# A change to a kernel

A Trainium2 kernel in raw Bass. Each change is traced through the code before it is run; then its result is given, and at the end why.

## The inputs

From the reference program:

~~~python
kernel_name = 'mk_conv_preact_d4_conv_nchw1024_r2_3c9fa2'
~~~

The reference program's inputs, by name, type and shape:

~~~text
x: float32 [8, 512, 32, 32]
L0_conv_conv_w: float32 [512, 537]
L0_conv_conv_b: float32 [512]
L1_conv_in_proj_w: float32 [1536, 512]
L1_conv_in_proj_b: float32 [1536]
L1_conv_dw_w: float32 [512, 1, 3]
L1_conv_dw_b: float32 [512]
L1_conv_dbc_w: float32 [34, 512]
L1_conv_dbc_b: float32 [34]
L1_conv_A_log: float32 [2, 8]
L1_conv_Dparam: float32 [2]
L1_conv_mobius: float32 [2, 4]
L1_conv_out_proj_w: float32 [512, 512]
L1_conv_out_proj_b: float32 [512]
L2_conv_weight: float32 [512, 512]
L2_conv_bias: float32 [512, 1]
L3_conv_weight: float32 [512, 512]
L3_conv_bias: float32 [512, 1]
~~~

## The kernel

This version passes the check below. Parts that the changes do not touch are left out, as marked.

~~~python
from contextlib import ExitStack
import numpy as np
import concourse.bass as bass
from concourse import mybir
F32, F16, I32 = mybir.dt.float32, mybir.dt.float16, mybir.dt.int32
ALU, ACT, AX = mybir.AluOpType, mybir.ActivationFunctionType, mybir.AxisListType
P = 128
B, C, H, W = 8, 512, 32, 32
N = H * W
KC = C // P
HALF = 512
NT = N // P
S, HEADS = 8, 2
DH = C // HEADS
J = 1 + 2 * S
ROW = DH + J
# ... lines 17 to 22 left out
EPS = 1e-5
# ... lines 24 to 70 left out
    before = (j[None, :] - (N - P) < v[:, None]).astype(np.float32)
    n = np.arange(N)
    return at, np.concatenate(cols, axis=1), before, np.stack([line[n % W], line[n // W]])
def build(nc, d):
    at, packed, before_np, _ = constants()
    with ExitStack() as ctx:
        def sb(name, shape, dt=F32):
            return ctx.enter_context(nc.sbuf_tensor(name, shape, dt))
        def sem(name):
            return ctx.enter_context(nc.semaphore(name))
        w_hi = {"L0": sb("w0_hi", [P, KC, C], F16), "in": sb("win_hi", [P, KC, 3 * C], F16),
                "L2": sb("w2_hi", [P, KC, C], F16), "L3": sb("w3_hi", [P, KC, C], F16)}
        w_lo = {"L0": sb("w0_lo", [P, KC, C], F16), "in": sb("win_lo", [P, KC, 3 * C], F16),
                "L2": sb("w2_lo", [P, KC, C], F16), "L3": sb("w3_lo", [P, KC, C], F16)}
# ... lines 85 to 88 left out
        def const(name):
            o, n = at[name]
            return cst[:, o:o + n]
        ident, upto, after, same8, after8 = map(const, ("ident", "upto", "after", "same8", "after8"))
        x = sb("x", [P, KC, N])
        x_next = sb("x_next", [P, KC, N])
        even = sb("even", [P, KC * N + 16])
        odd = sb("odd", [P, KC * N])
        gate = sb("gate", [P, KC, N])
        res = sb("res", [P, KC, N])
        rows = sb("rows", [P, HEADS * NT * ROW])
        work = sb("work", [P, 2 * N])
        work2 = sb("work2", [P, 7 * DH])
        arg8 = sb("arg8", [P, NT * T8, S])
        mvc = sb("mvc", [P, NT, T8, S])
        mv = sb("mv", [P, 2, NT, G])
        mv8 = sb("mv8", [P, NT, T8])
# ... lines 106 to 113 stand in the diff
        deq8 = sb("deq8", [P, HEADS, T8])
        amat = sb("amat", [P, HEADS, S])
        gdiag = sb("gdiag", [P, 2, NT])
# ... lines 117 to 123 left out
        yscan = even[:, 0:KC * N].rearrange("p (h c d) -> p h c d", h=HEADS, c=NT)
        rows4 = rows[:, :].rearrange("p (h t r) -> p h t r", h=HEADS, t=NT)
# ... lines 126 to 132 left out
        xn = x_next[:, :, :].rearrange("p k n -> p (k n)")
        pfac, qfac, pT, qT = (xn[:, a * N:(a + 1) * N] for a in range(4))
        mmat = work[:, 0:N]
        diag = work[:, N:2 * N]
        normed = work[:, :].rearrange("p (b n) -> p b n", b=2)
        tmp = work2[:, 0:3 * HALF].rearrange("p (b n) -> p b n", b=3)
# ... lines 139 to 151 stand in the diff
        d_y = [nc.dram_tensor(f"d_y{h}", (N, DH), F32, kind="Internal").ap() for h in range(HEADS)]
        B0, BIN, BCONV, BOUT, BL2, BL3, TAP, WMAX, SCL, INV = 0, 4, 16, 20, 24, 28, 32, 44, 48, 52
# ... lines 154 to 181 stand in the diff
        stage = {"L0": flat(x)[:, 0:KC * C], "L2": flat(x)[:, KC * C:2 * KC * C],
                 "L3": xn[:, 0:KC * C],
                 "in0": flat(gate), "in1": flat(res)[:, 0:2 * C]}
        in_stage = [flat(gate)[:, 0:3 * C], flat(gate)[:, 3 * C:6 * C], flat(res)[:, 0:3 * C], flat(res)[:, 3 * C:6 * C]] \
# ... lines 186 to 193 left out
        before = odd[:, 0:2 * N - P]
# ... lines 195 to 200 left out
        def _(eng):
            eng.dma_start(cst[:, :], d["cst"]).then_inc(s["cst_in"], 16)
            for name, k, v in wchunks:
                src, n = wsrc[name]
# ... lines 205 to 224 left out
            for k in range(KC):
                eng.dma_start(x_next[:, k, :], d["x"][0, k * P:(k + 1) * P, :]).then_inc(s["x_in"], 16)
            def image(i, last):
                wait(eng, "gram_ev", i, NT)
                wait(eng, "gram_pad", i, 5)
                eng.dma_start(d_gram.rearrange("t p w -> p t w"), gram).then_inc(s["gram_out"], 16)
                wait(eng, "gram_out", i, 16)
# ... lines 232 to 243 stand in the diff
                        eng.dma_start(x_next[:, k, :], d["x"][bass.ds(i + 1, 1), k * P:(k + 1) * P, :].rearrange("a p n -> (a p) n")).then_inc(s["x_in"], 16)
                for k in range(KC):
                    wait(eng, "res_added", i, 29 + k)
                    eng.dma_start(d["out"][bass.ds(i, 1), k * P:(k + 1) * P, :].rearrange("a p n -> (a p) n"), x[:, k, :]).then_inc(s["x_out"], 16)
            with eng.Fori(0, B - 1) as i:
                image(i, False)
            image(B - 1, True)
# ... lines 251 to 257 stand in the diff
            eng.wait_ge(s["zeros"], 1)
# ... lines 259 to 266 stand in the diff
                    wait(eng, "x_out", i, 0)
# ... lines 268 to 286 stand in the diff
                wait(eng, "row_ready", i, 1)
                wait(eng, "tok_ev", i, KC)
                eng.nop(nofuse=True)
# ... lines 290 to 323 stand in the diff
            eng.wait_ge(s["a_in"], 64)
            eng.wait_ge(s["par_in"], 16 * 14)
            act(amat[:, :, :].rearrange("p h s -> p (h s)"), mob[:, 8:24], ACT.Exp).then_inc(s["a_exp"], 1)
# ... lines 327 to 329 left out
            for n, (name, k, v) in enumerate(wchunks):
                act(w_hi[name][:, k, :], v, ACT.Copy, scale=par[:, SCL + WI[name]:SCL + WI[name] + 1]).then_inc(s["w_stage"], 1)
            for r in range(3):
                act(w_corr[32 * r:32 * r + 32, :], corr_stage[32 * r:32 * r + 32, :], ACT.Copy, scale=par[32 * r:32 * r + 32, SCL:SCL + 1]).then_inc(s["w_stage"], 1)
            eng.wait_ge(s["p_abcd"], 3)
            act(mob[:, 20:22], mob[:, 18:20], ACT.Sqrt).then_inc(s["p_sqrt"], 1)
            def hi(i, g, k, src):
# ... lines 337 to 351 stand in the diff
                wait(eng, "res_added", i, max(u - 2, 0))
                bank = bank_of[base + u % 8]
                act(tmp[:, u % 3, :], ps[bank][:, :], func, bias=par[:, bias + o:bias + o + 1],
                    scale=inv).then_inc(s["gemm_evac"], 1)
            def inv(name):
                return par[:, INV + WI[name]:INV + WI[name] + 1]
            def evac_unit(i, q):
                o3, half = divmod(q, 2)
                part, o = divmod(o3, KC)
                wait(eng, "gemm_done", i, 8 + q + 1)
                c = slice(half * HALF, (half + 1) * HALF)
                if part == 0:
                    if half == 0 and o >= 2:
                        wait(eng, "conv_mac", i, 3 * (o - 1))
                    dst = conv_in[:, o % 2, 1 + half * HALF:1 + (half + 1) * HALF]
                else:
                    dst = (gate, res)[part - 1][:, o, c]
                col = BIN + (0, 8, 4)[part] + o
                act(dst, ps[bank_of[8 + q]][:, :], ACT.Silu, bias=par[:, col:col + 1], scale=inv("in")).then_inc(s["gemm_evac"], 1)
# ... lines 371 to 379 stand in the diff
                    wait(eng, "gram_rb", i, half + 1)
# ... lines 381 to 395 stand in the diff
                    if q in (3, 5, 7):
                        conv_silu(i, (q - 3) // 2)
                fill = iter(range(8, 24))
                def filler(n):
                    for _ in range(n):
                        evac_unit(i, next(fill))
                tok_evac(i, 0)
                filler(1)
                conv_silu(i, 3)
                tok_evac(i, 1)
# ... lines 406 to 418 stand in the diff
                        scale=par[32 * h:32 * h + 8, 60:61]).then_inc(s["fac_gam"], 1)
# ... lines 420 to 426 stand in the diff
                            scale=const("keep")[:, h:h + 1]).then_inc(s["fac_ptq"], 1)
# ... lines 428 to 451 stand in the diff
            def tok_evac(i, k):
                wait(eng, "tok_mm", i, k + 1)
                for half in range(2):
# ... lines 455 to 462 stand in the diff
            eng.memset(par[:, WMAX:WMAX + 4], 0.0).then_inc(s["w_max"], 1)
            eng.wait_ge(s["cst_in"], 16)
# ... lines 465 to 549 left out
            for h in range(HEADS):
                for t in range(NT):
# ... lines 552 to 556 left out
                    TT(scr[2], scr[0], scr[1], ALU.add).then_inc(s["p_score"], 1)
                    eng.wait_ge(s["p_score"], c + 3)
                    eng.tensor_reduce(md8[:, 48 + t:49 + t], scr[2], AX.X, ALU.add).then_inc(s["p_score"], 1)
                    c += 4
                eng.wait_ge(s["p_score"], c)
                ins = eng.tensor_copy(rank[:, h, :], md8[:, 48:56])
                if h == 0:
                    ins.then_inc(s["p_score"], 1)
                    c += 1
# ... lines 566 to 617 stand in the diff
                                             ALU.mult, ALU.add, gdiag[:, 0, t:t + 1]).then_inc(s["gram_d"], 1)
                wait(eng, "gram_sqrt", i, 1)
                TS(gdiag[:, 1, :], gdiag[:, 1, :], 1e-12, None, ALU.max).then_inc(s["gram_r"], 1)
# ... lines 621 to 623 left out
                wait(eng, "yt_mm", i, 0)
# ... lines 625 to 627 left out
                for t in range(NT):
                    a, z = (64 if t == 0 else 0), (WIN - 64 if t == NT - 1 else WIN)
                    STT(gram[:, t, 2 + a:2 + z], gram_ps(t)[:, a:z], gdiag[:, 0, t:t + 1],
                        rnorm[:, t * P + a:t * P + z], ALU.mult, ALU.mult).then_inc(s["gram_ev"], 1)
                wait(eng, "gram_in", i, 16 * NT)
                TT(corr3[:, :, :, 0:TAPS], corr_tok.unsqueeze(2).broadcast_to([P, NT, 3, TAPS]),
                   const("inside").rearrange("p (t k) -> p t k", t=NT).unsqueeze(2).broadcast_to([P, NT, 3, TAPS]),
                   ALU.mult).then_inc(s["corr_msk"], 1)
# ... lines 636 to 642 stand in the diff
                    wait(eng, "conv_pad", i, 1)
                    if k >= 2:
                        wait(eng, "tok_mm", i, k - 1)
                    src, dst = conv_in[:, k % 2, :], conv_out[:, k % 2, :]
                    w = [par[:, TAP + 3 * k + j:TAP + 3 * k + j + 1] for j in range(3)]
                    TS(dst, src[:, 1:N + 1], w[1], par[:, BCONV + k:BCONV + k + 1], ALU.mult, ALU.add).then_inc(s["conv_mac"], 1)
                    wait(eng, "conv_mac", i, 3 * k + 1)
                    STT(dst, src[:, 0:N], w[0], dst, ALU.mult, ALU.add).then_inc(s["conv_mac"], 1)
# ... lines 651 to 654 left out
                for h in range(HEADS):
                    ins = TT(rows4[:, h, :, DH:ROW], ps[0][:, 0:NT * HEADS * J].rearrange("p (t h j) -> p h t j", t=NT, h=HEADS)[:, h],
# ... lines 657 to 680 left out
                for h in range(HEADS):
                    ins = TT(rows4[:, h, :, DH + 1:DH + 1 + S], rows4[:, h, :, DH + 1:DH + 1 + S],
                             rows4[:, h, :, DH].unsqueeze(2).broadcast_to([P, NT, S]), ALU.mult)
                ins.then_inc(s["row_ready"], 1)
                for h in range(HEADS):
                    scan_vec(i, h)
                for k in range(KC):
                    wait(eng, "yt_mm", i, k + 1)
# ... lines 689 to 702 stand in the diff
                right = const("right").rearrange("p (h g) -> p h g", h=HEADS)[:, h]
                TT(mv[:, 0], dtg, left.unsqueeze(1).broadcast_to([P, NT, G]), ALU.mult).then_inc(s["fac_mv"], 1)
                TT(mv[:, 1], dtg, right.unsqueeze(1).broadcast_to([P, NT, G]), ALU.mult).then_inc(s["fac_mv"], 1)
                TT(mv8[:, :, :], dt.unsqueeze(2).broadcast_to([P, NT, T8]),
                   const("within8").unsqueeze(1).broadcast_to([P, NT, T8]), ALU.mult).then_inc(s["fac_mv"], 1)
                TT(mvc[:, :, :, :], cst_c.unsqueeze(2).broadcast_to([P, NT, T8, S]),
                   const("eq8").unsqueeze(1).unsqueeze(3).broadcast_to([P, NT, T8, S]), ALU.mult).then_inc(s["fac_mv"], 1)
# ... lines 710 to 729 left out
                eng.tensor_reduce(md8[:, :], arg8[:, :, :], AX.X, ALU.add).then_inc(s["fac_8"], 1)
# ... lines 731 to 736 left out
                for c in range(NT - 1):
                    wait(eng, "dh_mm", i, 4 * h + c // 2 + 1)
                    inc = ps[dh_bank(c)][hp, (c % 2) * DH:(c % 2 + 1) * DH]
                    if c == 0:
                        eng.tensor_copy(hst[hp, 0, :], inc).then_inc(s["h_st"], 1)
                    else:
                        wait(eng, "h_st", i, 7 * h + c)
                        STT(hst[hp, c, :], hst[hp, c - 1, :], gam[hp, c:c + 1], inc, ALU.mult, ALU.add).then_inc(s["h_st"], 1)
                wait(eng, "fac_diag", i, h + 1)
                for half in range(2):
# ... lines 747 to 754 stand in the diff
                return eng.matmul(out, lhsT, rhs, start=start, stop=stop, skip_group_check=True, **kw)
            eng.wait_ge(s["cst_in"], 16)
            eng.wait_ge(s["w_max"], 1 + 2 * (len(wchunks) + 1))
            eng.transpose(ps[7][0:4, 0:P], par[:, WMAX:WMAX + 4], ident).then_inc(s["w_maxt"], 1)
            eng.wait_ge(s["w_maxr"], 2)
            mm(ps[7][:, 0:4], const("ones")[0:4, :], par[0:4, WMAX:WMAX + 4], True, True).then_inc(s["w_maxb"], 1)
            eng.wait_ge(s["p_rank"], 1)
# ... lines 762 to 768 stand in the diff
                a = ((w_hi[wname], his), (w_hi[wname], los), (w_lo[wname], his))
                for n, (w, v) in enumerate(a):
                    ins = mm(ps[bank][:, :], w[:, k, oc], v[:, k, c], start and n == 0, stop and n == 2)
# ... lines 772 to 795 stand in the diff
                    for k in range(KC):
                        for n, (l, r) in enumerate(((even_hi, even_hi), (even_hi, even_lo), (even_lo, even_hi))):
                            ins = mm(gram_ps(t)[:, a:z], l[:, k, tok], r[:, k, win], k == 0 and n == 0, k == KC - 1 and n == 2)
                    ins.then_inc(s["gram_mm"], 1)
                def main(u):
                    half, o = divmod(u, KC)
                    for k in range(KC):
                        passes("L0", even_hi, even_lo, o, half, k, bank_of[u], k == 0, False)
                def corr_part(u):
                    half, o = divmod(u, KC)
                    mm(ps[bank_of[u]][:, :], w_corr[0:96, o * P:(o + 1) * P], corr[0:96, half * HALF:(half + 1) * HALF],
                       False, True).then_inc(s["gemm_done"], 1)
                main(0)
                main(1)
                wait(eng, "gram_rd", i, 1)
                for half in range(2):
                    wait(eng, "gram_row", i, half)
                    mm(ps[7][:, :], const("ones"), rdiag[:, 4 * half:4 * half + 4, :].rearrange("p t k -> p (t k)"),
# ... lines 814 to 841 stand in the diff
                    part, o = divmod(o3, KC)
                    col = (0, 2, 1)[part] * KC + o
                    return passes("in", odd_hi, odd_lo, col, half, k, bank_of[8 + q], k == 0, k == KC - 1)
                def in_unit(q):
                    free_bank(i, 8 + q)
                    for k in range(KC):
                        ins = in_part(q, k)
                    ins.then_inc(s["gemm_done"], 1)
# ... lines 850 to 853 left out
                def filler(n):
                    for _ in range(n):
                        in_unit(next(fill))
                def tokens(k):
# ... lines 858 to 862 left out
                    for t in range(NT):
                        lhsT = conv_out[:, k % 2, t * P:(t + 1) * P]
                        ins = mm(ps[0][:, t * HEADS * J:(t + 1) * HEADS * J], lhsT, w_dbc[:, k, :],
# ... lines 866 to 868 left out
                    for t in range(NT):
                        ins = eng.transpose(ps[tok_banks[k % 2][t // 4]][:, (t % 4) * P:(t % 4 + 1) * P],
# ... lines 871 to 876 left out
                for h in range(HEADS):
# ... lines 878 to 887 left out
                    mm(b7[:, 2 * P:2 * P + 64].rearrange("p (c t) -> p c t", c=NT), after8, mv8[:, :, :], True, True)
                    mm(b7[0:40, 320:328], const("ones")[:, 0:40], r[:, :, DH], True, True).then_inc(s["fac_mm"], 1)
                    if h == 0:
                        wait(eng, "sp_z", i, 2)
                    else:
# ... lines 893 to 899 stand in the diff
                        wait(eng, "y_ev", i, 4)
                        wait(eng, "h_st", i, 7)
                    for a, f in enumerate((pfac, qfac)):
                        wait(eng, "fac_pq", i, 2 * h + a + 1)
                        for c in range(NT):
                            ins = eng.transpose(ps[3 + 2 * a + c // 4][:, (c % 4) * P:(c % 4 + 1) * P],
# ... lines 906 to 908 left out
                    for half in range(2):
                        wait(eng, "fac_ptq", i, 4 * h + (3 if half == 0 else 4))
                        for c in range(4 * half, 4 * half + 4):
                            ins = mm(ps[3 + half][:, (c % 4) * P:(c % 4 + 1) * P], pT[:, c * P:(c + 1) * P],
                                     qT[:, c * P:(c + 1) * P], True, True)
                        ins.then_inc(s["mm_m"], 1)
                    far = FAR_GROUP[h] * S
                    for c in range(NT - 1):
                        if c >= 4 and c % 2 == 0:
                            wait(eng, "h_st", i, 7 * h + c - 2)
                        ins = mm(ps[dh_bank(c)][32 * h:32 * h + 8, (c % 2) * DH:(c % 2 + 1) * DH],
# ... lines 920 to 927 stand in the diff
                        if j >= 2:
                            wait(eng, "y_ev", i, 4 * h + j - 1)
                        out = ps[3 + j % 2][:, (c % 2) * DH:(c % 2 + 1) * DH]
                        ins = mm(out, mmat[:, c * P:(c + 1) * P], r[:, c, 0:DH], True, c == 0)
                        if c > 0:
                            wait(eng, "h_st", i, 7 * h + c)
# ... lines 934 to 948 stand in the diff
                    half, o = divmod(u, KC)
                    return mm(ps[bank_of[32 + u]][:, :], w_out[:, k, o * P:(o + 1) * P],
                              gate[:, k, half * HALF:(half + 1) * HALF], k == 0, k == KC - 1)
                def split_part(stg, u, k):
# ... lines 953 to 972 stand in the diff
    from concourse.bass_utils import run_bass_kernel_spmd as run
    g = {k: np.asarray(v) for k, v in inputs.items()}
    _, packed, before, grid = constants()
# ... lines 976 to 1004 left out
~~~

## The check

Each version is built for the chip and then run in the instruction-level simulator with its race detector on. The run must end, and the outputs must be finite and agree with the reference within bounds. A version can fail by a data race, a semaphore race, a deadlock, NaN or inf, wrong values, a read of memory that it has not written, or a refusal by the build. The simulator fills memory that was never written with NaN and refuses most reads of bytes that still belong to an earlier tile.

## Change 1, to the kernel above

~~~diff
--- before.py
+++ after.py
@@ -106,8 +106,8 @@
         md8 = sb("md8", [P, NT * T8])
         gam = sb("gam", [P, NT])
         sm = sb("sm", [P, 8, 16])
-        bn = sb("bn", [P, 2, 2, 6])
-        st = sb("st", [P, 2, 8])
+        bn = sb("bn", [P, KC, 2, 6])
+        st = sb("st", [P, KC, 8])
         par = sb("par", [P, 64])
         corr = sb("corr", [P, 2 * HALF], F16)
         rank = sb("rank", [P, HEADS, NT], I32)
@@ -139,13 +139,13 @@
         hst = work2[:, :].rearrange("p (c d) -> p c d", c=7)
         bdbc_sb = sb("bdbc_sb", [P, HEADS * J])
         ps = [ctx.enter_context(nc.psum_tensor(f"bank{i}", [P, HALF], F32)) for i in range(8)]
-        gn_ps = [ps[7][:, 4 * a:4 * a + 2] for a in range(2)]
+        gn_ps = ps[7][:, 0:2]
         gram_ps = lambda t: ps[t // 2][:, (t % 2) * WIN:(t % 2 + 1) * WIN]
         tok_banks = ((4, 5), (6, 3))
-        yt_banks = ((3, 4), (5, 6))
+        yt_banks = ((3, 4), (5, 6), (3, 4), (3, 4))
         dh_bank = lambda c: 5 + (c // 2) % 2
-        bank_of = ([4, 5, 6, 0, 1, 2, 4, 5] + [0, 1, 2, 3, 6, 4, 5, 0] + [1, 2] * 8
-                   + [0, 1, 2, 3, 4, 5, 6, 0] + [1, 2, 3, 4, 5, 6, 0, 1] + [2, 3, 4, 5, 6, 0, 1, 2])
+        bank_of = ([4, 5, 6, 0, 1, 2, 3, 4] + [0, 1, 2, 3, 6, 4, 5, 0] + [1, 2] * 8
+                   + [0, 1, 2, 5, 6, 3, 4, 0] + [1, 2, 3, 4, 5, 6, 0, 1] + [2, 3, 4, 5, 6, 0, 1, 2])
         bank_free = [max([p + 1 for p in range(n) if bank_of[p] == bank_of[n]], default=0) for n in range(56)]
         d_gram = nc.dram_tensor("d_gram", (NT, P, PITCH), F32, kind="Internal").ap()
         d_scan = [nc.dram_tensor(f"d_scan{h}", (N, ROW), F32, kind="Internal").ap() for h in range(HEADS)]
@@ -154,28 +154,30 @@
         WI = {"L0": 0, "in": 1, "L2": 2, "L3": 3}
         names = """w_in w_stage w_done w_max w_maxt w_maxr w_maxb w_scl w_corrz par_in cst_in
             p_abcd p_sqrt p_score p_rank a_in a_exp
-            x_in x_out gn_raw gn_stat gn_sum gn_var gn_neg gn_rstd gn_bias gn_hi gn_split
+            x_in x_out gn_raw gn_stat gn_sum gn_got gn_var gn_neg gn_rstd gn_bias gn_hi gn_split
             gram_mm gram_d gram_sqrt gram_r gram_rd gram_rb gram_row gram_ev gram_pad gram_out gram_in corr_msk corr_t corr_cp corr_lo
             gemm_done gemm_evac res_added
-            conv_pad conv_mac conv_act tok_mm tok_ev dbc_mm sp_z sp_dve sp_act row_ready scattered scanrows
-            fac_mv fac_mm fac_arg fac_exp fac_gam fac_pq fac_8 fac_diag fac_tp fac_ptq mm_m m_ev dh_mm h_st y_mm y_ev y_out y_in
+            conv_pad conv_mac conv_act tok_mm tok_ev dbc_mm sp_z sp_dve sp_act row_ready scattered0 scattered1 scanrows0 scanrows1
+            fac_mv fac_mm fac_arg fac_exp fac_gam fac_pq fac_8 fac_diag fac_tp fac_ptq mm_m m_ev dh_mm h_st y_mm y_ev y_out0 y_out1 y_in0 y_in1
             yt_mm y_gate y_res silu2 zeros""".split()
         s = {n: sem(n) for n in names}
-        per = dict(x_in=16 * KC, x_out=16 * KC, gn_raw=48, gn_stat=16, gn_sum=16, gn_var=32, gn_neg=16, gn_rstd=16,
+        per = dict(x_in=16 * KC, x_out=16 * KC, gn_raw=48, gn_stat=16, gn_sum=16, gn_got=16, gn_var=16, gn_neg=16, gn_rstd=16,
                    gn_bias=16, gn_hi=16, gn_split=32,
                    gram_mm=NT, gram_d=NT, gram_sqrt=1, gram_r=2, gram_rd=1, gram_rb=2, gram_row=2, gram_ev=NT,
                    gram_pad=5, gram_out=16, gram_in=16 * NT, corr_msk=1, corr_t=2, corr_cp=2, corr_lo=2,
                    gemm_done=56, gemm_evac=56, res_added=32,
                    conv_pad=1, conv_mac=3 * KC, conv_act=KC, tok_mm=KC, tok_ev=KC, dbc_mm=1, sp_z=2,
-                   sp_dve=10, sp_act=2, row_ready=1, scattered=16 * HEADS * NT, scanrows=16 * HEADS,
+                   sp_dve=10, sp_act=2, row_ready=1, scattered0=16 * NT, scattered1=16 * NT, scanrows0=16, scanrows1=16,
                    fac_mv=8, fac_mm=2 * HEADS, fac_arg=3 * HEADS, fac_exp=3 * HEADS, fac_gam=HEADS, fac_pq=2 * HEADS,
                    fac_8=5 * HEADS, fac_diag=HEADS, fac_tp=4 * HEADS, fac_ptq=4 * HEADS, mm_m=2 * HEADS,
                    m_ev=2 * HEADS, dh_mm=4 * HEADS, h_st=7 * HEADS, y_mm=4 * HEADS, y_ev=4 * HEADS,
-                   y_out=16 * HEADS, y_in=16 * HEADS * NT, yt_mm=KC, y_gate=KC, y_res=KC, silu2=8)
+                   y_out0=16, y_out1=16, y_in0=16 * NT, y_in1=16 * NT, yt_mm=KC, y_gate=KC, y_res=KC, silu2=8)
         primed = {"x_out": 16}
         def wait(eng, name, i, n):
             if n or name in primed:
                 eng.wait_ge(s[name], i * per[name] + n + primed.get(name, 0))
+        def gn_split_n(g, k):
+            return 8 * g + 2 * k + 2
         block = ctx.enter_context(nc.Block())
         wsrc = {"L0": (d["w0t"], C), "in": (d["wint"], 3 * C), "L2": (d["w2t"], C), "L3": (d["w3t"], C)}
         flat = lambda t: t[:, :, :].rearrange("p k n -> p (k n)")
@@ -232,12 +234,12 @@
                 for t in range(NT):
                     band = bass.AP(d_gram.tensor, d_gram.offset + t * P * PITCH, [[PITCH + 1, P], [W, 5], [1, 5]])
                     eng.dma_start(corr_tok[:, t, :].rearrange("p (r c) -> p r c", r=5), band).then_inc(s["gram_in"], 16)
-                wait(eng, "scattered", i, 16 * HEADS * NT)
                 for h in range(HEADS):
-                    eng.dma_start(rows4[:, h], d_scan[h].rearrange("(c p) r -> p c r", p=P)).then_inc(s["scanrows"], 16)
+                    wait(eng, f"scattered{h}", i, 16 * NT)
+                    eng.dma_start(rows4[:, h], d_scan[h].rearrange("(c p) r -> p c r", p=P)).then_inc(s[f"scanrows{h}"], 16)
                 for h in range(HEADS):
                     wait(eng, "y_ev", i, 4 * (h + 1))
-                    eng.dma_start(d_y[h].rearrange("(c p) r -> p c r", p=P), yscan[:, h]).then_inc(s["y_out"], 16)
+                    eng.dma_start(d_y[h].rearrange("(c p) r -> p c r", p=P), yscan[:, h]).then_inc(s[f"y_out{h}"], 16)
                 if not last:
                     wait(eng, "y_mm", i, 4 * HEADS)
                     for k in range(KC):
@@ -251,7 +253,7 @@
             eng.wait_ge(s["x_out"], B * per["x_out"] + primed["x_out"])
         @block.gpsimd
         def _(eng):
-            halfexp = st[:, :, 7:8]
+            minus_half = st[:, :, 7:8]
             eng.sem_inc(s["x_out"], primed["x_out"])
             eng.memset(corr_stage, 0.0).then_inc(s["w_corrz"], 1)
             eng.memset(st[:, :, :], -0.5).then_inc(s["zeros"], 1)
@@ -259,8 +261,8 @@
             eng.wait_ge(s["p_rank"], 1)
             def rstd(i, g, k):
                 q = 4 * g + k
-                wait(eng, "gn_var", i, 2 * q + 2)
-                eng.tensor_tensor(st[:, k % 2, 4:5], st[:, k % 2, 3:4], halfexp[:, k % 2, :], ALU.pow).then_inc(s["gn_rstd"], 1)
+                wait(eng, "gn_var", i, q + 1)
+                eng.tensor_tensor(st[:, k, 4:5], st[:, k, 3:4], minus_half[:, k, :], ALU.pow).then_inc(s["gn_rstd"], 1)
             def add(i, u, src, base):
                 half, o = divmod(u % 8, KC)
                 if u == 0:
@@ -268,19 +270,15 @@
                 wait(eng, "gemm_evac", i, base + u % 8 + 1)
                 c = slice(half * HALF, (half + 1) * HALF)
                 eng.tensor_tensor(x[:, o, c], src[:, o, c], tmp[:, u % 3, :], ALU.add).then_inc(s["res_added"], 1)
-            def image(i):
-                for k in range(KC):
-                    rstd(i, 0, k)
+            for k in range(KC):
+                rstd(0, 0, k)
+            def image(i, last):
                 eng.memset(gram[:, :, 0:2], 0.0).then_inc(s["gram_pad"], 1)
                 eng.memset(gram[:, :, 2 + WIN:PITCH], 0.0).then_inc(s["gram_pad"], 1)
                 eng.memset(gram[:, 0, 2:2 + 64], 0.0).then_inc(s["gram_pad"], 1)
                 eng.memset(gram[:, NT - 1, 2 + WIN - 64:2 + WIN], 0.0).then_inc(s["gram_pad"], 1)
                 eng.memset(corr3[:, :, :, TAPS:], 0.0).then_inc(s["gram_pad"], 1)
-                for u in range(8):
-                    add(i, u, x_next, 0)
-                    if u >= 5:
-                        rstd(i, 1, u - 5)
-                rstd(i, 1, 3)
+                adds(i, 0, x_next, 0)
                 wait(eng, "gemm_done", i, 8)
                 eng.nop(nofuse=True)
                 eng.memset(conv_in[:, :, 0:N + 2:N + 1], 0.0).then_inc(s["conv_pad"], 1)
@@ -290,34 +288,45 @@
                 for h in range(HEADS):
                     for t in range(NT):
                         eng.indirect_dma_start(d_scan[h], bass.IndirectOffsetOnAxis(ap=rank[:, h, t:t + 1], axis=0),
-                                               rows4[:, h, t, :], None).then_inc(s["scattered"], 16)
-                for h in range(HEADS):
+                                               rows4[:, h, t, :], None).then_inc(s[f"scattered{h}"], 16)
+                def diagonal(h):
                     wait(eng, "fac_8", i, 5 * h + 5)
                     wait(eng, "m_ev", i, 2 * h)
                     eng.tensor_tensor(diag.rearrange("p (c b t) -> p c b t", c=NT, t=T8),
                                       md8[:, :].rearrange("p (c t) -> p c t", c=NT).unsqueeze(2).broadcast_to([P, NT, 16, T8]),
                                       const("block16").unsqueeze(1).unsqueeze(3).broadcast_to([P, NT, 16, T8]),
                                       ALU.mult).then_inc(s["fac_diag"], 1)
-                for h in range(HEADS):
-                    wait(eng, "y_out", i, 16 * HEADS)
-                    wait(eng, "y_mm", i, 4 * HEADS)
+                def gather(h):
+                    wait(eng, f"y_out{h}", i, 16)
+                    wait(eng, "y_mm", i, 4 * (h + 1))
                     eng.nop(nofuse=True)
                     for t in range(NT):
                         eng.indirect_dma_start(ytok[h][:, t, :], None, d_y[h],
-                                               bass.IndirectOffsetOnAxis(ap=rank[:, h, t:t + 1], axis=0)).then_inc(s["y_in"], 16)
+                                               bass.IndirectOffsetOnAxis(ap=rank[:, h, t:t + 1], axis=0)).then_inc(s[f"y_in{h}"], 16)
+                diagonal(0)
+                diagonal(1)
+                gather(0)
+                gather(1)
                 for k in range(KC):
                     wait(eng, "y_gate", i, k + 1)
                     wait(eng, "gemm_evac", i, 32)
                     eng.tensor_tensor(gate[:, k, :], gate[:, k, :], res[:, k, :], ALU.add).then_inc(s["y_res"], 1)
-                for stg, base in ((1, 32), (2, 40), (3, 48)):
-                    for u in range(8):
-                        add(i, 8 * stg + u, x, base)
-                        if stg < 3 and u >= 5:
-                            rstd(i, stg + 1, u - 5)
-                    if stg < 3:
-                        rstd(i, stg + 1, 3)
-            with eng.Fori(0, B) as i:
-                image(i)
+                adds(i, 1, x, 32)
+                adds(i, 2, x, 40)
+                for u in range(8):
+                    add(i, 24 + u, x, 48)
+                    if 2 <= u < 6 and not last:
+                        rstd(i + 1, 0, u - 2)
+            def adds(i, stg, src, base):
+                for u in range(8):
+                    add(i, 8 * stg + u, src, base)
+                    if u >= 6:
+                        rstd(i, stg + 1, u - 6)
+                rstd(i, stg + 1, 2)
+                rstd(i, stg + 1, 3)
+            with eng.Fori(0, B - 1) as i:
+                image(i, False)
+            image(B - 1, True)
         @block.scalar
         def _(eng):
             act = eng.activation
@@ -337,15 +346,12 @@
                 q = 4 * g + k
                 dst = (even_hi, odd_hi)[g % 2]
                 wait(eng, "gn_bias", i, q + 1)
-                if g == 0:
-                    wait(eng, "gemm_done", i, 0)
-                if g == 1:
-                    wait(eng, "gemm_done", i, 0)
                 if g == 2:
-                    wait(eng, "y_out", i, 16 * HEADS)
+                    wait(eng, "y_out0", i, 16)
+                    wait(eng, "y_out1", i, 16)
                 if g == 3:
                     wait(eng, "gemm_done", i, 32)
-                act(dst[:, k, :], src[:, k, :], ACT.Identity, bias=st[:, k % 2, 5:6], scale=st[:, k % 2, 4:5]).then_inc(s["gn_hi"], 1)
+                act(dst[:, k, :], src[:, k, :], ACT.Identity, bias=st[:, k, 5:6], scale=st[:, k, 4:5]).then_inc(s["gn_hi"], 1)
             def evac_res(i, u, base, bias, inv, func):
                 half, o = divmod(u % 8, KC)
                 wait(eng, "gemm_done", i, base + u % 8 + 1)
@@ -371,9 +377,16 @@
                 if part == 1:
                     wait(eng, "gemm_evac", i, 8 + q + 1)
                     act(dst, dst, ACT.Silu).then_inc(s["silu2"], 1)
-            def image(i):
-                for k in range(KC):
-                    hi(i, 0, k, x_next)
+            for k in range(KC):
+                hi(0, 0, k, x_next)
+            def evacs(i, u0, base, bias, scale, func):
+                for u in range(8):
+                    evac_res(i, u0 + u, base, bias, scale, func)
+                    if u >= 6:
+                        hi(i, u0 // 8 + 1, u - 6, x)
+                hi(i, u0 // 8 + 1, 2, x)
+                hi(i, u0 // 8 + 1, 3, x)
+            def image(i, last):
                 wait(eng, "gram_d", i, NT)
                 act(gdiag[:, 1, :], gdiag[:, 0, :], ACT.Sqrt).then_inc(s["gram_sqrt"], 1)
                 for half in range(2):
@@ -381,15 +394,8 @@
                     act(rnorm[:, 64 + half * HALF:64 + (half + 1) * HALF], ps[7][:, :], ACT.Copy).then_inc(s["gram_row"], 1)
                 for half in range(2):
                     wait(eng, "corr_t", i, half + 1)
-                    act(corr[0:96, half * HALF:(half + 1) * HALF], ps[(7, 3)[half]][0:96, :], ACT.Copy).then_inc(s["corr_cp"], 1)
-                for u in range(8):
-                    evac_res(i, u, 0, B0, inv("L0"), ACT.Relu)
-                    if u == 5:
-                        hi(i, 1, 0, x)
-                    if u == 6:
-                        hi(i, 1, 1, x)
-                hi(i, 1, 2, x)
-                hi(i, 1, 3, x)
+                    act(corr[0:96, half * HALF:(half + 1) * HALF], ps[7][0:96, :], ACT.Copy).then_inc(s["corr_cp"], 1)
+                evacs(i, 0, 0, B0, inv("L0"), ACT.Relu)
                 wait(eng, "conv_pad", i, 1)
                 for q in range(8):
                     evac_unit(i, q)
@@ -406,13 +412,12 @@
                 filler(1)
                 tok_evac(i, 2)
                 filler(1)
-                tok_evac(i, 3)
-                filler(1)
                 wait(eng, "sp_dve", i, 1)
                 act(sm[:, 4, :], sm[:, 3, :], ACT.Exp, scale=-1.0).then_inc(s["sp_act"], 1)
                 wait(eng, "sp_dve", i, 2)
                 act(sm[:, 6, :], sm[:, 5, :], ACT.Ln).then_inc(s["sp_act"], 1)
-                filler(6)
+                tok_evac(i, 3)
+                filler(7)
                 for h in range(HEADS):
                     wait(eng, "fac_mm", i, 2 * h + 2)
                     act(gam[32 * h:32 * h + 8, :], ps[7][32 * h:32 * h + 8, 320:328], ACT.Exp,
@@ -420,7 +425,7 @@
                     for n, t in enumerate((pfac, qfac, arg8[:, :, :].rearrange("p a s -> p (a s)"))):
                         wait(eng, "fac_arg", i, 3 * h + n + 1)
                         act(t, t, ACT.Exp).then_inc(s["fac_exp"], 1)
-                    filler(2)
+                    filler(2 - h)
                     for half in range(2):
                         wait(eng, "fac_tp", i, 4 * h + half + 1)
                         act(pT[:, half * HALF:(half + 1) * HALF], ps[3 + half][:, :], ACT.Copy,
@@ -428,24 +433,18 @@
                     for half in range(2):
                         wait(eng, "fac_tp", i, 4 * h + half + 3)
                         act(qT[:, half * HALF:(half + 1) * HALF], ps[5 + half][:, :], ACT.Copy).then_inc(s["fac_ptq"], 1)
-                    if h == 0:
-                        filler(2)
+                    filler(1 + h)
                     for j in range(4):
                         wait(eng, "y_mm", i, 4 * h + j + 1)
                         act(yscan[:, h, 2 * j:2 * j + 2, :], ps[3 + j % 2][:, :].rearrange("p (c d) -> p c d", c=2),
                             ACT.Copy).then_inc(s["y_ev"], 1)
-                for u in range(8):
-                    evac_res(i, 8 + u, 32, BOUT, 1.0, ACT.Silu)
-                    if u >= 5:
-                        hi(i, 2, u - 5, x)
-                hi(i, 2, 3, x)
-                for u in range(8):
-                    evac_res(i, 16 + u, 40, BL2, inv("L2"), ACT.Identity)
-                    if u >= 5:
-                        hi(i, 3, u - 5, x)
-                hi(i, 3, 3, x)
+                evacs(i, 8, 32, BOUT, 1.0, ACT.Silu)
+                evacs(i, 16, 40, BL2, inv("L2"), ACT.Identity)
                 for u in range(8):
                     evac_res(i, 24 + u, 48, BL3, inv("L3"), ACT.Identity)
+                    if 3 <= u < 7 and not last:
+                        wait(eng, "gemm_done", i, 48)
+                        hi(i + 1, 0, u - 3, x_next)
             def conv_silu(i, k):
                 wait(eng, "conv_mac", i, 3 * k + 3)
                 act(conv_out[:, k % 2, :], conv_out[:, k % 2, :], ACT.Silu).then_inc(s["conv_act"], 1)
@@ -455,8 +454,9 @@
                     ins = act(rows4[:, k // 2, 4 * half:4 * half + 4, (k % 2) * P:(k % 2) * P + P],
                               ps[tok_banks[k % 2][half]][:, :].rearrange("p (t c) -> p t c", t=4), ACT.Copy)
                 ins.then_inc(s["tok_ev"], 1)
-            with eng.Fori(0, B) as i:
-                image(i)
+            with eng.Fori(0, B - 1) as i:
+                image(i, False)
+            image(B - 1, True)
         @block.vector
         def _(eng):
             TT, TS, STT = eng.tensor_tensor, eng.tensor_scalar, eng.scalar_tensor_tensor
@@ -566,52 +566,64 @@
                     eng.wait_ge(s["p_score"], c)
             ins.then_inc(s["p_rank"], 1)
             eng.wait_ge(s["p_rank"], 1)
-            def gn_a(i, g, k, src):
-                q = 4 * g + k
+            def gn_stats(i, g, k, half, src):
                 if g == 0:
                     eng.wait_ge(s["x_in"], (i + 1) * per["x_in"])
                 else:
-                    wait(eng, "res_added", i, 8 * (g - 1) + 5 + k)
-                for half in range(2):
-                    eng.bn_stats(bn[:, k % 2, half, :], src[:, k, half * HALF:(half + 1) * HALF]).then_inc(s["gn_raw"], 1)
-                wait(eng, "gn_raw", i, 3 * q + 2)
-                eng.nop(nofuse=True)
-                eng.bn_aggr(st[:, k % 2, 0:2], bn[:, k % 2, :, :]).then_inc(s["gn_raw"], 1)
-                wait(eng, "gn_raw", i, 3 * q + 3)
-                STT(st[:, k % 2, 1:2], st[:, k % 2, 0:1], st[:, k % 2, 0:1], st[:, k % 2, 1:2],
+                    wait(eng, "res_added", i, 8 * (g - 1) + 4 * half + k + 1)
+                eng.bn_stats(bn[:, k, half, :], src[:, k, half * HALF:(half + 1) * HALF]).then_inc(s["gn_raw"], 1)
+            def gn_a(i, g, k, src):
+                q = 12 * g + 4 + 2 * k
+                gn_stats(i, g, k, 1, src)
+                wait(eng, "gn_raw", i, q + 1)
+                eng.bn_aggr(st[:, k, 0:2], bn[:, k, :, :]).then_inc(s["gn_raw"], 1)
+                wait(eng, "gn_raw", i, q + 2)
+                STT(st[:, k, 1:2], st[:, k, 0:1], st[:, k, 0:1], st[:, k, 1:2],
                     ALU.mult, ALU.add).then_inc(s["gn_stat"], 1)
             def gn_b(i, g, k):
                 q = 4 * g + k
-                sums = gn_ps[k % 2]
                 wait(eng, "gn_sum", i, q + 1)
-                eng.tensor_copy(st[:, k % 2, 0:2], sums).then_inc(s["gn_var"], 1)
-                wait(eng, "gn_var", i, 2 * q + 1)
-                STT(st[:, k % 2, 2:3], st[:, k % 2, 0:1], st[:, k % 2, 0:1], st[:, k % 2, 1:2],
+                eng.tensor_copy(st[:, k, 0:2], gn_ps).then_inc(s["gn_got"], 1)
+                wait(eng, "gn_got", i, q + 1)
+                STT(st[:, k, 2:3], st[:, k, 0:1], st[:, k, 0:1], st[:, k, 1:2],
                     ALU.mult, ALU.subtract).then_inc(s["gn_neg"], 1)
                 wait(eng, "gn_neg", i, q + 1)
-                TS(st[:, k % 2, 3:4], st[:, k % 2, 2:3], -1.0, EPS, ALU.mult, ALU.add).then_inc(s["gn_var"], 1)
+                TS(st[:, k, 3:4], st[:, k, 2:3], -1.0, EPS, ALU.mult, ALU.add).then_inc(s["gn_var"], 1)
             def gn_c(i, g, k, src):
                 q = 4 * g + k
                 wait(eng, "gn_rstd", i, q + 1)
-                STT(st[:, k % 2, 5:6], st[:, k % 2, 0:1], -1.0, st[:, k % 2, 4:5],
+                STT(st[:, k, 5:6], st[:, k, 0:1], -1.0, st[:, k, 4:5],
                     ALU.mult, ALU.mult).then_inc(s["gn_bias"], 1)
                 wait(eng, "gn_bias", i, q + 1)
-                TS(normed[:, k % 2, :], src[:, k, :], st[:, k % 2, 4:5], st[:, k % 2, 5:6],
+                TS(normed[:, k % 2, :], src[:, k, :], st[:, k, 4:5], st[:, k, 5:6],
                    ALU.mult, ALU.add).then_inc(s["gn_split"], 1)
             def gn_d(i, g, k):
                 q = 4 * g + k
                 his, los = ((even_hi, even_lo), (odd_hi, odd_lo))[g % 2]
                 wait(eng, "gn_hi", i, q + 1)
-                wait(eng, "gn_split", i, 2 * q + 1)
+                wait(eng, "gn_split", i, gn_split_n(g, k) - 1)
                 TT(los[:, k, :], normed[:, k % 2, :], his[:, k, :], ALU.subtract).then_inc(s["gn_split"], 1)
             def group_norm(i, g, src):
                 for k in range(KC):
-                    gn_a(i, g, k, src)
-                    gn_b(i, g, k)
-                    gn_c(i, g, k, src)
-                    gn_d(i, g, k)
-            def image(i):
-                group_norm(i, 0, x_next)
+                    gn_stats(i, g, k, 0, src)
+                gn_a(i, g, 0, src)
+                gn_a(i, g, 1, src)
+                gn_b(i, g, 0)
+                gn_a(i, g, 2, src)
+                gn_c(i, g, 0, src)
+                gn_b(i, g, 1)
+                gn_a(i, g, 3, src)
+                gn_d(i, g, 0)
+                gn_c(i, g, 1, src)
+                gn_b(i, g, 2)
+                gn_d(i, g, 1)
+                gn_c(i, g, 2, src)
+                gn_b(i, g, 3)
+                gn_d(i, g, 2)
+                gn_c(i, g, 3, src)
+                gn_d(i, g, 3)
+            group_norm(0, 0, x_next)
+            def image(i, last):
                 for t in range(NT):
                     wait(eng, "gram_mm", i, (t | 1) + 1)
                     eng.tensor_tensor_reduce(normed[:, 0, t * P:(t + 1) * P], gram_ps(t)[:, 64:64 + P], ident, 1.0, 0.0,
@@ -636,7 +648,7 @@
                 for half in range(2):
                     wait(eng, "corr_cp", i, half + 1)
                     c = slice(half * HALF, (half + 1) * HALF)
-                    TT(corr[32:64, c], ps[(7, 3)[half]][32:64, :], corr[32:64, c], ALU.subtract).then_inc(s["corr_lo"], 1)
+                    TT(corr[32:64, c], ps[7][32:64, :], corr[32:64, c], ALU.subtract).then_inc(s["corr_lo"], 1)
                 group_norm(i, 1, x)
                 for k in range(KC):
                     wait(eng, "gemm_evac", i, 8 + 2 * k + 2)
@@ -689,14 +701,16 @@
                     wait(eng, "silu2", i, 8)
                     for half in range(2):
                         c = slice(half * HALF, (half + 1) * HALF)
-                        ins = TT(gate[:, k, c], ps[yt_banks[k % 2][half]][:, :], gate[:, k, c], ALU.mult)
+                        ins = TT(gate[:, k, c], ps[yt_banks[k][half]][:, :], gate[:, k, c], ALU.mult)
                     ins.then_inc(s["y_gate"], 1)
                 group_norm(i, 2, x)
                 group_norm(i, 3, x)
+                if not last:
+                    group_norm(i + 1, 0, x_next)
             def scan_vec(i, h):
                 r = rows4[:, h]
                 dt, wgt, cst_c = r[:, :, DH], r[:, :, DH + 1:DH + 1 + S], r[:, :, DH + 1 + S:ROW]
-                wait(eng, "scanrows", i, 16 * HEADS)
+                wait(eng, f"scanrows{h}", i, 16)
                 wait(eng, "fac_mm", i, 2 * h)
                 dtg = dt.unsqueeze(2).broadcast_to([P, NT, G])
                 left = const("left").rearrange("p (h g) -> p h g", h=HEADS)[:, h]
@@ -747,8 +761,9 @@
                     wait(eng, "mm_m", i, 2 * h + half + 1)
                     c = slice(half * HALF, (half + 1) * HALF)
                     TT(mmat[:, c], ps[3 + half][:, :], diag[:, c], ALU.add).then_inc(s["m_ev"], 1)
-            with eng.Fori(0, B) as i:
-                image(i)
+            with eng.Fori(0, B - 1) as i:
+                image(i, False)
+            image(B - 1, True)
         @block.tensor
         def _(eng):
             def mm(out, lhsT, rhs, start, stop, **kw):
@@ -762,7 +777,9 @@
             eng.wait_ge(s["w_done"], len(wchunks) * 2 + 2)
             def gn_sum(i, g, k):
                 wait(eng, "gn_stat", i, 4 * g + k + 1)
-                mm(gn_ps[k % 2], const("group_mean"), st[:, k % 2, 0:2], True, True).then_inc(s["gn_sum"], 1)
+                if g or k:
+                    wait(eng, "gn_got", i, 4 * g + k)
+                mm(gn_ps, const("group_mean"), st[:, k, 0:2], True, True).then_inc(s["gn_sum"], 1)
             def passes(wname, his, los, o, half, k, bank, start, stop):
                 c = slice(half * HALF, (half + 1) * HALF)
                 oc = slice(o * P, (o + 1) * P)
@@ -772,24 +789,25 @@
                 return ins
             def free_bank(i, n):
                 wait(eng, "gemm_evac", i, bank_free[n])
-                if 35 <= n <= 38:
+                if bank_of[n] >= 3 and 35 <= n <= 36:
+                    wait(eng, "y_gate", i, 2)
+                if bank_of[n] >= 3 and 37 <= n <= 38:
                     wait(eng, "y_gate", i, KC)
-            def behind(i, g, base, ready, part):
+            def behind(i, g, base, ready, part, first=3):
                 for k in range(KC):
-                    if g is not None and k in (1, 2):
-                        gn_sum(i, g, k + 1)
+                    if g is not None and k < 2:
+                        gn_sum(i, g, k + 2)
                     ready(k)
-                    for u in range(3):
+                    for u in range(first):
                         if k == 0:
                             free_bank(i, base + u)
                         ins = part(u, k)
                         if k == KC - 1:
                             ins.then_inc(s["gemm_done"], 1)
-            def image(i):
-                for k in range(KC):
-                    gn_sum(i, 0, k)
+            for k in range(KC):
+                gn_sum(0, 0, k)
+            def image(i, last):
                 wait(eng, "gn_split", i, 2 * KC)
-                wait(eng, "gemm_evac", i, 0)
                 for t in range(NT):
                     a, z = (64 if t == 0 else 0), (WIN - 64 if t == NT - 1 else WIN)
                     tok, win = slice(t * P, (t + 1) * P), slice(t * P - 64 + a, t * P - 64 + z)
@@ -814,28 +832,26 @@
                        True, True).then_inc(s["gram_rb"], 1)
                 main(2)
                 wait(eng, "gram_ev", i, NT)
-                for u in (3, 4, 5):
+                for u in (3, 4, 5, 6):
                     main(u)
                 wait(eng, "corr_msk", i, 1)
                 wait(eng, "gram_pad", i, 5)
                 wait(eng, "gram_row", i, 2)
                 for half in range(2):
+                    wait(eng, "corr_lo", i, half)
                     for t in range(4):
-                        ins = eng.transpose(ps[(7, 3)[half]][0:96, t * P:(t + 1) * P],
+                        ins = eng.transpose(ps[7][0:96, t * P:(t + 1) * P],
                                             corr3[:, 4 * half + t].rearrange("p a k -> p (a k)"), ident)
                     ins.then_inc(s["corr_t"], 1)
-                wait(eng, "corr_lo", i, 1)
                 for u in (0, 1, 2, 3):
                     corr_part(u)
                 wait(eng, "corr_lo", i, 2)
-                for u in (4, 5):
+                for u in (4, 5, 6):
                     corr_part(u)
-                for u in (6, 7):
-                    wait(eng, "gemm_evac", i, u - 5)
-                    main(u)
-                    corr_part(u)
-                    if u == 7:
-                        gn_sum(i, 1, 0)
+                free_bank(i, 7)
+                main(7)
+                gn_sum(i, 1, 0)
+                corr_part(7)
                 gn_sum(i, 1, 1)
                 def in_part(q, k):
                     o3, half = divmod(q, 2)
@@ -893,7 +909,7 @@
                         wait(eng, "fac_8", i, 1)
                     mm(ps[0][:, :].rearrange("p (c t s) -> p c t s", c=NT, t=T8).rearrange("p c t s -> p (c t s)"), same8,
                        mvc[:, :, :, :].rearrange("p c t s -> p (c t s)"), True, True).then_inc(s["fac_mm"], 1)
-                    filler(2)
+                    filler(2 - h)
                     if h == 0:
                         wait(eng, "tok_ev", i, KC)
                     else:
@@ -920,8 +936,7 @@
                                  pfac[:, c * P + far:c * P + far + S], r[:, c, 0:DH], True, True)
                         if c % 2 == 1 or c == NT - 2:
                             ins.then_inc(s["dh_mm"], 1)
-                    if h == 0:
-                        filler(2)
+                    filler(1 + h)
                     for c in range(NT):
                         j = c // 2
                         wait(eng, "m_ev", i, 2 * h + 2)
@@ -934,15 +949,16 @@
                             ins = mm(out, qT[far:far + S, c * P:(c + 1) * P], hst[far:far + S, c - 1, :], False, True)
                         if c % 2 == 1:
                             ins.then_inc(s["y_mm"], 1)
-                for k in range(KC):
+                def y_chunk(k):
                     if k == 0:
-                        wait(eng, "y_in", i, 16 * HEADS * NT)
                         wait(eng, "y_ev", i, 4 * HEADS)
                         wait(eng, "h_st", i, 7 * HEADS)
+                    if k % 2 == 0:
+                        wait(eng, f"y_in{k // 2}", i, 16 * NT)
                     if k >= 2:
-                        wait(eng, "y_gate", i, k - 1)
+                        wait(eng, "y_gate", i, (1, 3)[k - 2])
                     for t in range(NT):
-                        ins = eng.transpose(ps[yt_banks[k % 2][t // 4]][:, (t % 4) * P:(t % 4 + 1) * P],
+                        ins = eng.transpose(ps[yt_banks[k][t // 4]][:, (t % 4) * P:(t % 4 + 1) * P],
                                             ytok[k // 2][:, t, (k % 2) * P:(k % 2 + 1) * P], ident)
                     ins.then_inc(s["yt_mm"], 1)
                 def out_part(u, k):
@@ -953,20 +969,28 @@
                     half, o = divmod(u, KC)
                     his, los = ((even_hi, even_lo), (odd_hi, odd_lo))[stg % 2]
                     return passes("L%d" % stg, his, los, o, half, k, bank_of[24 + 8 * stg + u], k == 0, k == KC - 1)
-                def stage_gemm(stg, base, ready, part):
-                    behind(i, stg if stg > 1 else None, base, ready, part)
-                    for u in range(3, 8):
+                def stage_gemm(stg, base, ready, part, first=3):
+                    behind(i, stg if stg > 1 else None, base, ready, part, first)
+                    for u in range(first, 8):
                         free_bank(i, base + u)
                         for k in range(KC):
                             ins = part(u, k)
                         ins.then_inc(s["gemm_done"], 1)
                         if stg < 3 and u >= 6:
                             gn_sum(i, stg + 1, u - 6)
-                stage_gemm(1, 32, lambda k: wait(eng, "y_res", i, k + 1), out_part)
+                        if stg == 3 and u < 7 and not last:
+                            gn_sum(i + 1, 0, u - 3)
+                def y_ready(k):
+                    if k in (0, 2):
+                        y_chunk(k)
+                        y_chunk(k + 1)
+                    wait(eng, "y_res", i, k + 1)
+                stage_gemm(1, 32, y_ready, out_part, 5)
                 stage_gemm(2, 40, lambda k: wait(eng, "gn_split", i, 2 * (8 + k) + 2), lambda u, k: split_part(2, u, k))
                 stage_gemm(3, 48, lambda k: wait(eng, "gn_split", i, 2 * (12 + k) + 2), lambda u, k: split_part(3, u, k))
-            with eng.Fori(0, B) as i:
-                image(i)
+            with eng.Fori(0, B - 1) as i:
+                image(i, False)
+            image(B - 1, True)
     return nc
 def kernel(**inputs):
     import concourse.bacc as bacc
~~~

### Trace

1. Hunks, in order.
- `bn`, `st`: second dimension goes from 2 to KC.
- `gn_ps` becomes one slice, `ps[7][:, 0:2]`; `yt_banks` gets four entries; `bank_of` changes at units 6, 7 and 35 to 38.
- Semaphores: `gn_got` is new, `gn_var` drops to 16, and scattered, scanrows, y_out and y_in are split by head.
- Sync: waits per head.
- GpSimd: `rstd` indexing; `adds`; `diagonal` and `gather`; the group 0 rstd of image i+1 moves into stage 3; last image peeled.
- ScalarE: `hi` indexing; `evacs`; group 0 of image i+1 inside stage 3; filler counts.
- VectorE: group norm software-pipelined; group 0 hoisted before the loop and to the image tail.
- TensorE: `gn_sum` through one bank slice; both correction halves in bank 7; `y_chunk` inside stage 1; group 0 sums of i+1 in stage 3; `wait(eng, "gemm_evac", i, 0)` removed.

2. Do the `gn_raw` counts still match? Half 0 stats give 1 to 4, then each `gn_a` gives a stats and an aggregate increment. For k=0, `q=12*g+4`, and the waits are 5 and 6. For k=3, q=10, and the waits are 11 and 12. Four groups make 48, which is `per`. The split order is c0, d0, c1, d1, c2, d2, c3, d3, so d_k waits 8g+2k+1 and produces 8g+2k+2. Exact.

3. Can `st[:, k]` be overwritten while ScalarE or GpSimd still reads it? `gn_d(g,k)` waits `gn_hi` for the same k, and `gn_c` waits `gn_rstd`. All `gn_d` of a group come before the next group's `gn_a`. Closed. `normed[:, k % 2]`: c2 follows d0 and c3 follows d1, both on VectorE. The readers are VectorE's own instructions, with other waits between.

4. Is the single `gn_ps` overwritten early? `gn_sum` waits `gn_got` 4g+k, the copy of its predecessor. The exception is g=0, k=0. There the predecessor is (i,3,3), whose copy precedes the `gn_split` count 32 that stage 3's `ready(3)` waits for on TensorE. Closed. Against the correction work in bank 7, `gn_sum(i, 1, 0)` comes after `corr_lo` 2. The half 1 transposes wait `corr_lo` 1, which follows `corr_cp` 1, so both half 0 readers are finished.

5. Stage 1 banks. Units 32 to 36 use banks 0, 1, 2, 5, 6, and units 37, 38 use 3, 4. `y_chunk(0)` writes banks 3 and 4, `y_chunk(1)` banks 5 and 6. Units 35 and 36 wait `y_gate` 2. Chunk 2 (banks 3, 4) waits `y_gate` 1, and chunk 3 (the same banks) waits 3. Units 37 and 38 wait `y_gate` 4. The gather of head 0 waits `y_out0` and `y_mm` 4, and chunk 0 waits `y_in0` 128. Closed. ScalarE filler units: 1+1+1+7 and then 2+1+1+2, 16 in all, equal to range(8, 24).

6. Does the pipelined group 0 of image i+1 deadlock in stage 3? TensorE issues sum k after unit k+3. GpSimd issues rstd k after add k+2, which needs evacuation 48+k+3. ScalarE issues hi k after evacuation of unit k+3. Sum 3, after unit 6, waits b2, which stands after d0 and c1. d0 needs hi 0, which stands after evacuation 52 (unit 3, already computed) and needs c0 from rstd 0. c1 needs rstd 1 after add 27, needing evacuation 52. hi 3 needs rstd 3 after add 29, needing evacuation 54, which stands before hi 2. No cycle.

7. Writes into `even_hi` for i+1: stage 2 reads even, stage 3 reads odd. ScalarE does `wait(eng, "gemm_done", i, 48)` first, and `even_lo` follows through `gn_hi`. `x_next` is loaded after `y_mm` 8, when pfac, qfac, pT and qT are finished with, and the statistics wait `x_in` at (i+2)*64. Closed.

8. Now the image boundary for PSUM. The gram matmuls write `gram_ps(t)`, bank t//2, so banks 0 to 3. Stage 3 units 48 to 55 use banks 2, 3, 4, 5, 6, 0, 1, 2. Unit 55 therefore occupies bank 2, and its reader is `evac_res(i, 31, 48, ...)` on ScalarE. The question is what makes gram t=4 of image i+1 wait for that read.

9. Before the change, `hi(i, 0, k, x_next)` stood at the start of ScalarE's image, after all eight evacuations of the previous stage 3. TensorE's `wait(eng, "gn_split", i, 2 * KC)` needs gn_hi 4 of that group, so it implied evacuation 56. The removed `gemm_evac` wait had n=0 with an unprimed name and emitted nothing, so its loss changes nothing.

10. After the change, `if 3 <= u < 7 and not last` puts hi(i+1, 0, 3) after `evac_res` of u=6, with u=7 issued afterwards. Hence `gn_split` at (i+1)*32+8 implies only `gemm_evac` up to i*56+55, units 48 to 54. Increment 56, for unit 55, is not in the chain.

11. Is there another path? For i=0, TensorE ends with unit 55 and its `gemm_done`, then waits `gn_split` >= 40, then issues t=0..7. The printed gram loop holds only `mm` calls and `gram_mm` increments. `free_bank` is not called there. sum 3 of i+1 waits `gn_got`, a VectorE copy that depends on hi 0, earlier still. GpSimd's rstd 3 stands after add 29, which needs evacuation 54. Its add 31, the one needing 56, feeds nothing TensorE waits on before the gram. VectorE's d3 needs hi 3 and its own c3. No path exists.

12. So ScalarE's read of all 512 columns of `ps[2]` for unit 55 and TensorE's gram t=4 write, starting with k=0, n=0, `start` true, are unordered. The Trainium skill's page on PSUM says a TensorE write and a ScalarE read on one bank × quadrant at once is a collision error, so bank ordering is required even where timing is kind. Banks 0, 1 and 3 are covered by evacuations 54, 55 and 50. The gap recurs at every image boundary, including the one before the peeled last image.

13. Could the timing hide it? Gram t=0..3 run first, 12 matmuls each, and the evacuation of unit 55 waits only `gemm_done` 56 and `res_added` 29. Values might well survive, but the race detector judges order, not timing.

14. Weighing: counts, the stage 3 pipeline, single-slice statistics and stage 1 banks all close. The unordered bank 2 pair at the image boundary remains, with no printed wait to close it. The forecast is a data race on PSUM bank 2, between unit 55's evacuation and the next image's gram.

Verdict before the run: it fails with a data race (chance of passing: 8 in 100).

### Result

The version failed with a data race.

~~~text
PsumBankConflict: PSUM bank conflict (core 0): PE WRITE(bank2) and the earlier Activation READ(bank2) both use PSUM bank 2, partitions 0-31, and nothing orders them: the earlier instruction is Activation instruction #150 and engine PE is only synchronized with Activation instructions through #149.
Prior Instruction I-1434 : ACT Activation wait:S[res_added]>=R[Activation_tmp_1431] out=[dt.float32@work2_set+512:[[1792, 128], [1, 512]]] in=[dt.float32@bank2_set:[[512, 128], [1, 512]], dt.float32@par_set+31:[[64, 128], [1, 1]], dt.float32@par_set+55:[[64, 128], [1, 1]], 0] func=ActivationFunctionType.Identity  update:S[gemm_evac]++1
Current Instruction I-3552 :  PE Matmult out=[dt.float32@bank2_set:[[512, 128], [1, 256]]] in=[dt.float16@even_set+448:[[8224, 128], [1, 256]], dt.float16@even_set+512:[[8224, 128], [1, 128]]] start_tensor_calc=True stop_tensor_calc=False tile_size=(128, 128) tile_position=(0, 0) 
~~~

## Why change 1 failed

Another version passed the same check. Against the failing version:

~~~diff
--- before.py
+++ after.py
@@ -576,6 +576,7 @@
                 q = 12 * g + 4 + 2 * k
                 gn_stats(i, g, k, 1, src)
                 wait(eng, "gn_raw", i, q + 1)
+                eng.nop(nofuse=True)
                 eng.bn_aggr(st[:, k, 0:2], bn[:, k, :, :]).then_inc(s["gn_raw"], 1)
                 wait(eng, "gn_raw", i, q + 2)
                 STT(st[:, k, 1:2], st[:, k, 0:1], st[:, k, 0:1], st[:, k, 1:2],
@@ -988,6 +989,8 @@
                 stage_gemm(1, 32, y_ready, out_part, 5)
                 stage_gemm(2, 40, lambda k: wait(eng, "gn_split", i, 2 * (8 + k) + 2), lambda u, k: split_part(2, u, k))
                 stage_gemm(3, 48, lambda k: wait(eng, "gn_split", i, 2 * (12 + k) + 2), lambda u, k: split_part(3, u, k))
+                if not last:
+                    wait(eng, "gemm_evac", i, 56)
             with eng.Fori(0, B - 1) as i:
                 image(i, False)
             image(B - 1, True)
~~~

The pair is in bank 2. The reading side has `par_set+31` (BL3 + 3), `par_set+55` (INV + 3) and `work2_set+512` (31 % 3 = 1), so it is `evac_res(i, 24 + u, 48, ...)` with u = 7, unit 55. `bank_of[55]` is 2. The writing side has `even_set+448` and `even_set+512`, so it is gram t = 4 of the next image, bank 4 // 2 = 2.

ScalarE now issues `hi(i + 1, 0, 3, x_next)` after the evacuation of u = 6 and before that of u = 7. TensorE's `wait(eng, "gn_split", i, 2 * KC)` therefore implies `gemm_evac` only up to 55 of that image. The message says the same: synchronized through #149, while the read is #150. The gram loop has no `free_bank`. Formerly `hi(i, 0, k, x_next)` followed all eight evacuations, which protected the same gram lines.

`wait(eng, "gemm_evac", i, 56)` under `if not last` orders the read before the next gram, a real cure.

The rule is in the message and in the Trainium skill's PSUM page: two engines on one bank and quadrant must be ordered. The page measures an error status and wrong reads on an overlap, so a run on the chip can go wrong when the two overlap. Gram t = 0 to 3 run first, so how often they would is not run.

The trace in hindsight. The forecast was right. Steps 10 and 11 decided it: the group 0 chain stops at `gemm_evac` 55 and no other wait reaches 56. Step 12 named the pair the message names, unit 55's read and gram t = 4, both in `ps[2]`. The recount agrees: units 53, 54 and 49 cover banks 0, 1 and 3 with evacuations 54, 55 and 50, and 12 matmuls stand in each gram block. Step 9 explains correctly why the old order was safe. The result settles that nothing else orders the pair. Step 13's remark that values might survive on timing is not run.

To carry over. When work of the next iteration is moved ahead of the last PSUM evacuations of the current one, recheck every matmul that relied on that work's semaphore to imply those evacuations, bank by bank.
